# A change to a kernel

A Trainium2 kernel in Tile for eight cores. Each change is traced through the code before it is run; then its result is given, and at the end why.

## The inputs

From the reference program:

~~~python
kernel_name = 'mk_flamingo_gated_d1_seqx_r8_c08aa6'
~~~

The reference program's inputs, by name, type and shape, before any split over the cores:

~~~text
x: bfloat16 [128, 64, 128]
ctx_1024: bfloat16 [128, 64, 128]
g_xattn: bfloat16 [1]
g_ffn: bfloat16 [1]
L0_ffn_router_w: bfloat16 [8, 128]
L0_ffn_experts_bias: bfloat16 [8]
L0_ffn_w1: bfloat16 [8, 128, 256]
L0_ffn_w3: bfloat16 [8, 128, 256]
L0_ffn_w2: bfloat16 [8, 256, 128]
L0_ffn_sw1: bfloat16 [1, 128, 256]
L0_ffn_sw3: bfloat16 [1, 128, 256]
L0_ffn_sw2: bfloat16 [1, 256, 128]
~~~

## The kernel

This version passes the check below.

~~~python
import concourse.bass as bass
from concourse import mybir
from concourse.masks import make_identity
BF = mybir.dt.bfloat16
F32 = mybir.dt.float32
ALU = mybir.AluOpType
AF = mybir.ActivationFunctionType
AX = mybir.AxisListType
ENG = mybir.EngineType
SHARD = ("core_a", "core_b", "hbm")
NT = 8
OFF = [0, 16, 48, 96, 160]
EXPERTS = (8, 0, 1, 2, 3, 4, 5, 6, 7)
CHUNKS = [2, 2, 2, 2]
STARTS = [sum(CHUNKS[:i]) for i in range(len(CHUNKS))]
NC = len(CHUNKS)
ORDER = """
warm warm warm warm warm warm warm warm warm warm warm warm warm warm warm warm st1,0 vone,0 vone,1 vone,2 vone,3 mask,0 warm kk,0,ACT warm warm warm
pow1,0 vt,0,0,ACT warm warm vt,0,1,ACT warm st1,1 warm warm warm warm warm warm kk,1,ACT warm warm qd,0,0 warm vt,1,1,ACT pow1,1 warm nmr,0 warm st1,2
vt,2,0,ACT warm warm qa,0,1 warm warm warm warm vt,1,0,ACT warm warm qk,0,0,1 kk,2,ACT warm nmr,1 warm qk,0,3,0 warm warm qa,1,1 rwp pow1,2 qkr,0,0
qk,0,1,0 tg qa,1,0 qkr,0,3 qk,0,2,0 vt,2,1,ACT qkr,0,1 qk,1,0,1 kk,3,ACT qk,1,3,0 qkr,0,2 vt,3,1,ACT vt,3,0,ACT warm qk,1,1,0 warm warm warm warm warm
warm warm max,0 warm warm warm warm warm warm warm warm rwT qk,1,2,0 sub,0 warm warm warm nmr,2 warm exp,0,96,160 st1,3 warm warm exp,0,0,96 warm
qa,2,1 mask,1 pv,0,0,1 qa,2,0 qkr,1,0 pv,0,3,0 qkr,1,3 pow1,3 qkr,1,1 pv,0,2,0 pvr,0,3 qk,2,1,1 pv,0,1,0 pvr,0,0 qk,2,3,0 pvr,0,2 pvr,0,1 qk,2,2,1
qk,2,0,0 nmr,3 qkr,1,2 qd,3,0 qa,3,1 rc,0 warm warm warm warm max,1 warm warm warm warm warm warm tmp,0 sub,1 qk,3,2,0 warm warm warm warm exp,1,96,160
warm warm exp,1,0,96 warm x1,0 mask,2 pv,1,2,1 pv,1,0,0 qkr,2,1 st2,0 qkr,2,3 qkr,2,0 pv,1,3,0 qkr,2,2 warm qk,3,1,0 pow2,0 pvr,1,3 max,2 pv,1,1,1
pvr,1,0 x2,0,0,DVE pvr,1,2 nm2,0 qk,3,0,0 x2,0,1,ACT tp,0,0 qk,3,3,0 sub,2 warm exp,2,0,96 tp,0,1 exp,2,96,160 pvr,1,1 pv,2,1,0 pv,2,2,1 xT,0 mask,3
qkr,3,2 pv,2,0,0 pv,2,3,0 lg,0 g,0,0 g,0,1 mx,0 rc,1 qkr,3,1 tau,0 cmp,0 u,0,0 tmp,1 qkr,3,0 qkr,3,3 x1,1 pvr,2,3 sg,0,0 max,3 tanh,0 pvr,2,2 sg,0,1
cw,0,POOL st2,1 g,0,2 us,0,0 pvr,2,1 sg,0,2 g,0,3 pow2,1 cp,0 pvr,2,0 sg,0,3 sub,3 cT,0,DVE g,0,4 rc,2 cb,0 hp,0,0 x2,1,0,DVE g,0,5 tmp,2 tp,1,0 x2,1,1,DVE warm
warm x1,2 tp,1,1 y,0,0 exp,3,96,160 st2,2 xT,1 exp,3,0,96 lg,1 pv,3,2,1 pv,3,3,0 mx,1 pv,3,1,0 pvr,3,3 sg,0,4 cmp,1 tau,1 pvr,3,1 tanh,1 pow2,2 g,0,6
pvr,3,2 cw,1,POOL x2,2,0,DVE x2,2,1,DVE xu,0,1,DVE pv,3,0,1 xu,0,2,DVE cp,1 xu,0,3,DVE u,0,1 xu,0,4,DVE u,0,2 cT,1,DVE us,0,1 xu,0,5,DVE pvr,3,0 cb,1 xu,0,6,DVE
tp,2,0 tp,2,1 rc,3 xT,2 u,0,3 hp,0,1 hd,0,2 lg,2 us,0,3 tmp,3 y,0,2 mx,2 sg,0,5 x1,3 u,0,4 hp,0,3 u,0,5 tau,2 sg,0,6 cmp,2 y,0,1 st2,3 g,0,7 us,0,5
g,0,8 tanh,2 hd,0,4 sg,0,7 hp,0,5 y,0,3 u,0,6 xu,0,7,DVE g,1,0 sg,0,8 xu,0,8,DVE y,0,4 hd,0,6 pow2,3 u,0,7 sg,1,0 y,0,5 hd,0,7 u,0,8 cw,2,POOL y,0,6 us,0,8
g,1,1 x2,3,0,DVE y,0,7 nm2,3 xu,1,2,DVE xu,1,1,POOL sg,1,1 u,1,0 xu,1,3,DVE xu,1,4,DVE cp,2 g,1,2 x2,3,1,ACT cT,2,DVE hp,0,8 u,1,1 us,1,0 cb,2 tp,3,0
tp,3,1 g,1,3 hd,1,1 sg,1,2 u,1,2 hp,1,0 xT,3 y,0,8 hd,1,2 sg,1,3 u,1,3 lg,3 us,1,3 g,1,4 ob,0 xu,1,5,POOL u,1,4 mx,3 sg,1,4 g,1,5 xu,1,6,DVE y,1,0
tau,3 hp,1,3 cmp,3 us,1,4 y,1,1 xu,1,7,DVE xu,1,8,DVE g,1,6 tanh,3 sg,1,5 y,1,2 u,1,5 cw,3,POOL sg,1,6 y,1,3 hd,1,5 g,1,7 u,1,6 sg,1,7 hp,1,4 g,1,8 cp,3
y,1,5 us,1,6 cT,3,DVE u,1,7 xu,2,1,DVE cb,3 g,2,0 sg,1,8 xu,2,2,DVE hp,1,6 u,1,8 hd,1,7 sg,2,0 y,1,4 g,2,1 hd,1,8 u,2,0 sg,2,1 xu,2,3,POOL g,2,2 xu,2,4,DVE
u,2,1 hd,2,0 sg,2,2 xu,2,5,POOL g,2,3 y,1,6 xu,2,6,DVE sg,2,3 u,2,2 send,0 xu,2,7,POOL hd,2,1 g,2,4 y,1,7 sg,2,4 g,2,5 xu,2,8,POOL hd,2,2 y,1,8 sg,2,5
u,2,3 g,2,6 ob,1 us,2,3 u,2,4 g,2,7 send,1 sg,2,6 y,2,0 hp,2,3 u,2,5 us,2,4 y,2,1 y,2,2 hd,2,5 u,2,6 hp,2,4 sg,2,7 y,2,3 g,2,8 hd,2,6 u,2,7 sg,2,8
g,3,0 xu,3,2,DVE xu,3,1,POOL u,2,8 xu,3,4,DVE us,2,7 xu,3,6,DVE y,2,4 xu,3,7,DVE g,3,1 xu,3,3,POOL sg,3,0 xu,3,8,DVE y,2,5 hd,2,8 y,2,6 sg,3,1
xu,3,5,POOL u,3,0 g,3,2 hd,3,0 hp,2,7 y,2,8 sg,3,2 u,3,1 g,3,3 hd,3,1 u,3,2 sg,3,3 g,3,4 y,2,7 hd,3,2 sg,3,4 u,3,3 g,3,5 ob,2 u,3,4 sg,3,5 hd,3,3 g,3,6
send,2 y,3,0 sg,3,6 y,3,1 hd,3,4 u,3,5 g,3,7 y,3,2 hd,3,5 sg,3,7 u,3,6 g,3,8 us,3,6 u,3,7 y,3,3 sg,3,8 y,3,4 hp,3,6 hd,3,7 u,3,8 y,3,5 hd,3,8 y,3,7
y,3,6 y,3,8 ob,3 send,3
"""
def input_shard_spec():
    return {"x": (SHARD, None, None), "ctx_1024": (SHARD, None, None)}
def kernel(tc, ins, outs):
    nc = tc.nc
    V, A, P, M, S = nc.vector, nc.scalar, nc.gpsimd, nc.tensor, nc.sync
    order = [(t[0], tuple(int(v) if v.lstrip('-').isdigit() else v for v in t[1:])) for t in (o.split(",") for o in ORDER.split())]
    x_d = ins["x"][:, :, :].rearrange("b s f -> (b s) f").rearrange("(p t) f -> p t f", p=128)
    c_d = ins["ctx_1024"][:, :, :].rearrange("b s f -> (b s) f").rearrange("(p t) f -> p t f", p=128)
    out_v = outs[0][:, :, :].rearrange("b s f -> (b s) f").rearrange("(r p t) f -> p r t f", r=8, p=128)
    with (
        tc.tile_pool(name="const", bufs=1) as cst,
        tc.tile_pool(name="work", bufs=NC) as wk,
        tc.tile_pool(name="ffn", bufs=4) as fp,
        tc.tile_pool(name="psS", bufs=1, space=bass.MemoryType.PSUM) as psS,
        tc.tile_pool(name="psG", bufs=2, space=bass.MemoryType.PSUM) as psG,
        tc.tile_pool(name="dram", bufs=2, space=bass.MemoryType.DRAM) as drm,
    ):
        wz = cst.tile([128, 128], BF, name="wz")
        V.memset(wz[:], 0.0)
        x_s = cst.tile([128, NT, 128], BF, name="x_s")
        c_s = cst.tile([128, NT, 128], BF, name="c_s")
        for sl in (slice(0, CHUNKS[0]), slice(CHUNKS[0], NT)):
            S.dma_start(x_s[:, sl, :], x_d[:, sl, :])
            A.dma_start(c_s[:, sl, :], c_d[:, sl, :])
        gate_b = cst.tile([128, 2], BF, name="gate_b")
        S.dma_start(gate_b[:, 0:1], ins["g_xattn"][:].unsqueeze(0).to_broadcast([128, 1]))
        S.dma_start(gate_b[:, 1:2], ins["g_ffn"][:].unsqueeze(0).to_broadcast([128, 1]))
        rw_s = cst.tile([8, 128], BF, name="rw_s")
        S.dma_start(rw_s[:], ins["L0_ffn_router_w"][:, :])
        bias_s = cst.tile([1, 8], BF, name="bias_s")
        S.dma_start(bias_s[:], ins["L0_ffn_experts_bias"][:].unsqueeze(0))
        w1 = cst.tile([128, 9, 256], BF, name="w1")
        w3 = cst.tile([128, 9, 256], BF, name="w3")
        w2 = cst.tile([128, 9, 2, 128], BF, name="w2")
        S.dma_start(w1[:, 8:9, :], ins["L0_ffn_sw1"][:, :, :].rearrange("e d h -> d e h"))
        S.dma_start(w3[:, 8:9, :], ins["L0_ffn_sw3"][:, :, :].rearrange("e d h -> d e h"))
        S.dma_start(w2[:, 8:9], ins["L0_ffn_sw2"][:, :, :].rearrange("e (c h) d -> h e c d", c=2))
        for e0 in (0, 4):
            S.dma_start(w1[:, e0:e0 + 4, :], ins["L0_ffn_w1"][e0:e0 + 4].rearrange("e d h -> d e h"))
            S.dma_start(w3[:, e0:e0 + 4, :], ins["L0_ffn_w3"][e0:e0 + 4].rearrange("e d h -> d e h"))
            S.dma_start(w2[:, e0:e0 + 4].rearrange("h e c d -> h (e c) d"),
                        ins["L0_ffn_w2"][e0:e0 + 4].rearrange("e (c h) d -> h (e c) d", c=2))
        ident = cst.tile([128, 128], BF, name="ident")
        make_identity(nc, ident[:])
        mhalf = cst.tile([128, NT], F32, name="mhalf")
        P.memset(mhalf[:], -0.5)
        ones = cst.tile([1, 128], BF, name="ones")
        V.memset(ones[:], 1.0)
        masks = {}
        for T in sorted(set(CHUNKS)):
            m = cst.tile([128, 160, T], BF, name=f"mask{T}")
            P.memset(m[:], 0.0)
            for b in range(4):
                K = 4 * b + 4
                mb = m[:, OFF[b]:OFF[b + 1], :].rearrange("p (h k) t -> p h k t", h=4)
                for i in range(3):
                    P.memset(mb[:, i, K - 3 + i:K, :], -1e18)
            masks[T] = m
        tg = cst.tile([128, 2], F32, name="tg")
        rwT = cst.tile([128, 8], BF, name="rwT")
        obuf = cst.tile([128, NT, 128], BF, name="obuf")
        everys = [cst.tile([128, 8, T, 128], BF, name=f"every{c}") for c, T in enumerate(CHUNKS)]
        D = {}
        def tl(pool, name, c, shape, dt=BF, **kw):
            k = (name, c)
            if k not in D:
                D[k] = pool.tile(shape, dt, name=name, **kw)
            return D[k]
        def flat(ap, pat):
            return ap.rearrange(pat)
        def emit(kind, a, cc):
            c = a[0] if a else 0
            T = CHUNKS[c] if kind != "warm" else 2
            N = T * 128
            xs = x_s[:, STARTS[c]:STARTS[c] + T, :] if kind != "warm" else None
            cs = c_s[:, STARTS[c]:STARTS[c] + T, :] if kind != "warm" else None
            w = lambda name, shape, dt=BF: tl(wk, name, c, shape, dt)
            if kind == "tg":
                A.activation(tg[:], gate_b[:], AF.Tanh)
            elif kind == "rwp":
                D["rw"] = psS.tile([128, 8], BF, name="rw_p", tag="misc")
                M.transpose(D["rw"][:], rw_s[:], ident[0:8, 0:8])
            elif kind == "rwT":
                V.tensor_copy(rwT[:], D["rw"][:])
            elif kind == "warm":
                wm = tl(psS, "wm", 0, [128, 128], F32, tag="y")
                M.matmul(wm[:], wz[:], wz[:], start=True, stop=True)
            elif kind in ("st1", "st2"):
                src, mv = (xs, w("mva", [128, T, 2], F32)) if kind == "st1" else (w("x1", [128, T, 128], F32), w("mvb", [128, T, 2], F32))
                rs = w("rsa" if kind == "st1" else "rsb", [128, T], F32)
                st = w("sta" if kind == "st1" else "stb", [128, T, 6], F32)
                for t in range(T):
                    V.bn_stats(st[:, t, :], src[:, t, :])
                for t in range(T):
                    V.bn_aggr(mv[:, t, :], st[:, t, :])
                V.tensor_scalar(rs[:], mv[:, :, 1], 1e-5, None, op0=ALU.add)
            elif kind in ("pow1", "pow2"):
                rs = w("rsa" if kind == "pow1" else "rsb", [128, T], F32)
                P.tensor_tensor(rs[:], rs[:], mhalf[:, 0:T], op=ALU.pow)
            elif kind == "nmr":
                V.scalar_tensor_tensor(w("nmr", [128, T], F32)[:], w("mva", [128, T, 2], F32)[:, :, 0], -1.0,
                                       w("rsa", [128, T], F32)[:], op0=ALU.mult, op1=ALU.mult)
            elif kind == "sa":
                t, j = a[1:]
                src, mv = (xs, w("mva", [128, T, 2], F32)) if j == 1 else (w("x1", [128, T, 128], F32), w("mvb", [128, T, 2], F32))
                junk = wk.tile([128, 128], BF, name="junk")
                A.activation(junk[:], src[:, t, :], AF.Copy, scale=1.0 / 128, accum_out=mv[:, t, 0:1])
                A.activation(junk[:], src[:, t, :], AF.Square, scale=128 ** -0.5, accum_out=mv[:, t, 1:2])
            elif kind == "sv":
                mv = w("mva" if a[1] == 1 else "mvb", [128, T, 2], F32)
                rs = w("rsa" if a[1] == 1 else "rsb", [128, T], F32)
                V.scalar_tensor_tensor(rs[:], mv[:, :, 0], -1.0, mv[:, :, 0], op0=ALU.mult, op1=ALU.mult)
                V.scalar_tensor_tensor(rs[:], mv[:, :, 1], 1e-5, rs[:], op0=ALU.add, op1=ALU.add)
            elif kind == "nm2":
                V.scalar_tensor_tensor(w("nm2", [128, T], F32)[:], w("mvb", [128, T, 2], F32)[:, :, 0], -1.0,
                                       w("rsb", [128, T], F32)[:], op0=ALU.mult, op1=ALU.mult)
            elif kind in ("qd", "qa"):
                t = a[1]
                qt = w("q", [128, 16, 8, T])[:].rearrange("p h d t -> p (h d) t")[:, :, t]
                rs = w("rsa", [128, T], F32)
                if kind == "qd":
                    V.tensor_scalar(qt, xs[:, t, :], w("mva", [128, T, 2], F32)[:, t, 0:1], rs[:, t:t + 1],
                                    op0=ALU.subtract, op1=ALU.mult)
                else:
                    A.activation(qt, xs[:, t, :], AF.Identity, scale=rs[:, t:t + 1], bias=w("nmr", [128, T], F32)[:, t:t + 1])
            elif kind == "kk":
                (A.copy if a[1] == "ACT" else P.tensor_copy)(
                    w("kk", [128, 16, 8, T])[:].rearrange("p h d t -> p (h d) t"), cs.rearrange("p t f -> p f t"))
            elif kind == "vt":
                t = a[1]
                (A.copy if a[2] == "ACT" else P.tensor_copy)(
                    w("vt", [128, 9, 16, T])[:, 0:8, :, t], cs[:, t, :].rearrange("p (k d) -> p d k", d=8))
            elif kind == "vone":
                P.memset(w("vt", [128, 9, 16, T])[:, 8, :, :], 1.0)
            elif kind in ("mask", "qk", "qkr", "max", "sub", "exp"):
                prod = w("prod", [128, 160, 8, T])
                sc = tl(psS, "sc", c, [128, 160, T], F32, tag="sc") if kind != "qk" else None
                if kind == "mask":
                    M.matmul(sc[:].rearrange("p a t -> p (a t)"), ident[:], masks[T][:].rearrange("p a t -> p (a t)"),
                             start=True, stop=False, skip_group_check=True)
                elif kind == "exp":
                    lo, hi = a[1:]
                    A.activation(w("pe", [128, 160, T])[:, lo:hi, :].rearrange("p a t -> p (a t)"),
                                 sc[:, lo:hi, :].rearrange("p a t -> p (a t)"), AF.Exp, scale=8 ** -0.5)
                for b in (3, 2, 1, 0) if kind in ("max", "sub") else a[1:2] if kind in ("qk", "qkr") else ():
                    K = 4 * b + 4
                    rows = slice(OFF[b], OFF[b + 1])
                    if kind == "qk":
                        (P if a[2] else V).tensor_tensor(
                            prod[:, rows].rearrange("p (h k) d t -> p h k (d t)", h=4),
                            w("q", [128, 16, 8, T])[:, 4 * b:4 * b + 4].rearrange("p h d t -> p h (d t)").unsqueeze(2).to_broadcast([128, 4, K, 8 * T]),
                            w("kk", [128, 16, 8, T])[:, 0:K].rearrange("p h d t -> p h (d t)").unsqueeze(1).to_broadcast([128, 4, K, 8 * T]),
                            op=ALU.mult)
                    elif kind == "qkr":
                        for d in range(8):
                            M.matmul(sc[:, rows, :], ident[:], prod[:, rows, d, :], start=False, stop=(d == 7), skip_group_check=True)
                    elif kind == "max":
                        V.tensor_reduce(w("ngm", [128, 16, T])[:, 4 * b:4 * b + 4, :],
                                        sc[:, rows, :].rearrange("p (h k) t -> p h t k", h=4), axis=AX.X, op=ALU.max, negate=True)
                    else:
                        M.matmul(sc[:, rows, :].rearrange("p (h k) t -> p h k t", h=4), ident[:],
                                 w("ngm", [128, 16, T])[:, 4 * b:4 * b + 4, :].unsqueeze(2).to_broadcast([128, 4, K, T]),
                                 start=False, stop=True, skip_group_check=True)
            elif kind == "pv":
                b = a[1]
                K = 4 * b + 4
                (P if a[2] else V).tensor_tensor(
                    w("pv", [128, 16, 9, 16, T])[:, 4 * b:4 * b + 4, :, 0:K, :].rearrange("p h d k t -> p h d (k t)"),
                    w("pe", [128, 160, T])[:, OFF[b]:OFF[b + 1], :].rearrange("p (h k) t -> p h (k t)", h=4).unsqueeze(2).to_broadcast([128, 4, 9, K * T]),
                    w("vt", [128, 9, 16, T])[:, :, 0:K, :].rearrange("p d k t -> p d (k t)").unsqueeze(1).to_broadcast([128, 4, 9, K * T]),
                    op=ALU.mult)
            elif kind == "pvr":
                b = a[1]
                K = 4 * b + 4
                at = tl(psS, "at", c, [128, 16, 9, T], F32, tag="at")
                pv = w("pv", [128, 16, 9, 16, T])
                for k in range(K):
                    M.matmul(at[:, 4 * b:4 * b + 4].rearrange("p h d t -> p (h d) t"), ident[:],
                             pv[:, 4 * b:4 * b + 4, :, k, :].rearrange("p h d t -> p (h d) t"), start=(b == 3 and k == 0), stop=(k == K - 1),
                             skip_group_check=True)
            elif kind == "rc":
                V.reciprocal(w("rc", [128, 16, T], F32)[:], D["at", c][:, :, 8, :])
            elif kind == "tmp":
                V.tensor_tensor(w("tmp", [128, T, 128], F32)[:].rearrange("p t (h d) -> p h d t", d=8), D["at", c][:, :, 0:8, :],
                                w("rc", [128, 16, T], F32)[:].unsqueeze(2).to_broadcast([128, 16, 8, T]), op=ALU.mult)
            elif kind == "x1":
                V.scalar_tensor_tensor(w("x1", [128, T, 128], F32)[:].rearrange("p t f -> p (t f)"),
                                       w("tmp", [128, T, 128], F32)[:].rearrange("p t f -> p (t f)"), tg[:, 0:1],
                                       xs.rearrange("p t f -> p (t f)"), op0=ALU.mult, op1=ALU.add)
            elif kind == "x2":
                t = a[1]
                if a[2] == "ACT":
                    A.activation(w("x2", [128, T, 128])[:, t, :], w("x1", [128, T, 128], F32)[:, t, :], AF.Identity,
                                 scale=w("rsb", [128, T], F32)[:, t:t + 1], bias=w("nm2", [128, T], F32)[:, t:t + 1])
                else:
                    V.tensor_scalar(w("x2", [128, T, 128])[:, t, :], w("x1", [128, T, 128], F32)[:, t, :], w("mvb", [128, T, 2], F32)[:, t, 0:1],
                                    w("rsb", [128, T], F32)[:, t:t + 1], op0=ALU.subtract, op1=ALU.mult)
            elif kind == "tp":
                M.transpose(tl(psS, "tp", c, [128, T, 128], BF, tag="misc")[:, a[1], :], w("x2", [128, T, 128])[:, a[1], :], ident[:])
            elif kind == "xT":
                A.copy(w("xT", [128, T, 128])[:], D["tp", c][:])
            elif kind == "lg":
                lg = tl(psS, "lg", c, [128, T, 8], F32, tag="misc")
                for t in range(T):
                    M.matmul(lg[:, t, :], w("xT", [128, T, 128])[:, t, :], rwT[:], start=True, stop=False)
                    M.matmul(lg[:, t, :], ones[:], bias_s[:], start=False, stop=True)
            elif kind == "mx":
                for t in range(T):
                    V.max(w("mx", [128, T, 8], F32)[:, t, :], D["lg", c][:, t, :])
            elif kind == "tau":
                mx = w("mx", [128, T, 8], F32)
                V.tensor_tensor(w("tau", [128, T], F32)[:], mx[:, :, 0], mx[:, :, 1], op=ALU.subtract)
            elif kind == "tanh":
                tau = w("tau", [128, T], F32)
                A.activation(tau[:], tau[:], AF.Tanh, scale=0.5)
            elif kind == "cmp":
                mx, sel = w("mx", [128, T, 8], F32), w("sel", [128, 2, T, 8], F32)
                for j in range(2):
                    V.tensor_tensor(sel[:, j], D["lg", c][:], mx[:, :, j:j + 1].to_broadcast([128, T, 8]), op=ALU.is_ge)
            elif kind == "cw":
                tau, sel, w2nd = w("tau", [128, T], F32), w("sel", [128, 2, T, 8], F32), w("w2nd", [128, T], F32)
                eng = V if a[1] == "DVE" else P
                eng.tensor_tensor(sel[:, 0], sel[:, 0], tau[:].unsqueeze(2).to_broadcast([128, T, 8]), op=ALU.mult)
                eng.tensor_scalar(w2nd[:], tau[:], -0.5, 0.5, op0=ALU.mult, op1=ALU.add)
                eng.tensor_tensor(sel[:, 1], sel[:, 1], w2nd[:].unsqueeze(2).to_broadcast([128, T, 8]), op=ALU.mult)
                eng.tensor_tensor(w("cw", [128, T, 8])[:], sel[:, 0], sel[:, 1], op=ALU.add)
            elif kind == "cbp":
                e = a[1]
                cbp = psS.tile([128, T, 2, 128], F32, name="cbp", tag="misc")
                D["cbp", c, e] = cbp
                for t in range(T):
                    for j in range(2):
                        M.matmul(cbp[:, t, j, :], w("cw", [128, T, 8])[:, t, e + j:e + j + 1].to_broadcast([128, 128]), ident[:], start=True, stop=True)
            elif kind == "cbe":
                e = a[1]
                A.copy(w("cb", [128, T, 8, 128])[:, :, e:e + 2, :], D["cbp", c, e][:])
            elif kind == "cp":
                cp = tl(psS, "cp", c, [8 * T, 128], BF, tag="misc")
                M.transpose(cp[:], w("cw", [128, T, 8])[:].rearrange("p t e -> p (t e)"), ident[:])
            elif kind == "cT":
                (A.copy if a[1] == "ACT" else V.tensor_copy)(w("cT", [8 * T, 128])[:], D["cp", c][:])
            elif kind == "cb":
                cd = drm.tile([8 * T, 128], BF, name="cd")
                S.dma_start(cd[:], w("cT", [8 * T, 128])[:])
                S.dma_start(w("cb", [128, T, 8, 128])[:].rearrange("p t e n -> p (t e n)"),
                            cd[:].rearrange("a n -> (a n)").unsqueeze(0).to_broadcast([128, 8 * T * 128]))
            elif kind in ("xu", "g", "u", "sg", "us", "hp", "hd", "hs", "y"):
                i = a[1]
                e = EXPERTS[i]
                f = lambda name: tl(fp, name, (c, i), [128, 2, T, 128])
                xT = w("xT", [128, T, 128])
                if kind == "xu":
                    xu = D["xu", c, i] = fp.tile([128, T, 128], BF, name="xu", bufs=8)
                    (V if a[2] == "DVE" else P).tensor_tensor(xu[:], xT[:], w("cb", [128, T, 8, 128])[:, :, e, :], op=ALU.mult)
                elif kind in ("g", "u"):
                    ps = tl(psG, kind, (c, i), [128, 2, T, 128], F32)
                    src = xT if kind == "g" or i == 0 else D["xu", c, i]
                    for hc in range(2):
                        M.matmul(ps[:, hc].rearrange("p t n -> p (t n)"), (w1 if kind == "g" else w3)[:, e, hc * 128:hc * 128 + 128],
                                 src[:].rearrange("p t n -> p (t n)"), start=True, stop=True)
                elif kind == "sg":
                    A.activation(f("sg")[:], D["g", (c, i)][:], AF.Silu)
                elif kind == "us":
                    A.copy(f("us")[:], D["u", (c, i)][:])
                elif kind == "hp":
                    P.tensor_tensor(f("h")[:], f("sg")[:], f("us")[:], op=ALU.mult)
                elif kind == "hs":
                    V.tensor_tensor(f("h")[:], f("sg")[:], f("us")[:], op=ALU.mult)
                elif kind == "hd":
                    V.tensor_tensor(f("h")[:], f("sg")[:], D["u", (c, i)][:], op=ALU.mult)
                else:
                    y = tl(psS, "y", c, [128, T, 128], F32, tag="y")
                    D["ny", c] = D.get(("ny", c), 0) + 1
                    for hc in range(2):
                        for t in range(T):
                            M.matmul(y[:, t, :], f("h")[:, hc, t, :], w2[:, e, hc, :], start=(i == 0 and hc == 0 and t == 0),
                                     stop=(D["ny", c] == 9 and hc == 1), skip_group_check=True)
            elif kind == "ob":
                V.scalar_tensor_tensor(obuf[:, STARTS[c]:STARTS[c] + T, :].rearrange("p t f -> p (t f)"),
                                       D["y", c][:].rearrange("p t f -> p (t f)"), tg[:, 1:2],
                                       w("x1", [128, T, 128], F32)[:].rearrange("p t f -> p (t f)"), op0=ALU.mult, op1=ALU.add)
            elif kind == "send":
                cc.remote_dma_broadcast_einops(everys[c][:], obuf[:, STARTS[c]:STARTS[c] + T, :], remote_sem=cc.sems[c],
                                               repeat="R p t f -> S p R t f")
            elif kind == "out":
                cc.wait_inc(cc.sems[c], 16, acquire=[everys[c][:]])
                S.dma_start(out_v[:, :, STARTS[c]:STARTS[c] + T], everys[c][:])
        with tc.collective(replica_groups=[list(range(8))], shared_outs=[e[:] for e in everys], sems=NC) as cc:
            with tc.manual_schedule(engines={ENG.PE, ENG.DVE, ENG.Activation, ENG.Pool}):
                for kind, args in order:
                    emit(kind, args, cc)
            for c in range(NC):
                emit("out", (c,), cc)
~~~

## The check

Each version is built for the chip and then run in the instruction-level simulator with its race detector on. The run must end, and the outputs must be finite and agree with the reference within bounds. A version can fail by a data race, a semaphore race, a deadlock, NaN or inf, wrong values, a read of memory that it has not written, or a refusal by the build. The simulator fills memory that was never written with NaN and refuses most reads of bytes that still belong to an earlier tile. Tile gives a tile its slot at its first write; tiles of one tag take their slots in the order in which the code first writes them, while other ready work may be reordered; a deadlock over slots is found when the kernel is built.

## Change 1, to the kernel above

~~~diff
--- before.py
+++ after.py
@@ -15,31 +15,31 @@
 STARTS = [sum(CHUNKS[:i]) for i in range(len(CHUNKS))]
 NC = len(CHUNKS)
 ORDER = """
-warm warm warm warm warm warm warm warm warm warm warm warm warm warm warm warm st1,0 vone,0 vone,1 vone,2 vone,3 mask,0 warm kk,0,ACT warm warm warm
-pow1,0 vt,0,0,ACT warm warm vt,0,1,ACT warm st1,1 warm warm warm warm warm warm kk,1,ACT warm warm qd,0,0 warm vt,1,1,ACT pow1,1 warm nmr,0 warm st1,2
-vt,2,0,ACT warm warm qa,0,1 warm warm warm warm vt,1,0,ACT warm warm qk,0,0,1 kk,2,ACT warm nmr,1 warm qk,0,3,0 warm warm qa,1,1 rwp pow1,2 qkr,0,0
-qk,0,1,0 tg qa,1,0 qkr,0,3 qk,0,2,0 vt,2,1,ACT qkr,0,1 qk,1,0,1 kk,3,ACT qk,1,3,0 qkr,0,2 vt,3,1,ACT vt,3,0,ACT warm qk,1,1,0 warm warm warm warm warm
-warm warm max,0 warm warm warm warm warm warm warm warm rwT qk,1,2,0 sub,0 warm warm warm nmr,2 warm exp,0,96,160 st1,3 warm warm exp,0,0,96 warm
-qa,2,1 mask,1 pv,0,0,1 qa,2,0 qkr,1,0 pv,0,3,0 qkr,1,3 pow1,3 qkr,1,1 pv,0,2,0 pvr,0,3 qk,2,1,1 pv,0,1,0 pvr,0,0 qk,2,3,0 pvr,0,2 pvr,0,1 qk,2,2,1
-qk,2,0,0 nmr,3 qkr,1,2 qd,3,0 qa,3,1 rc,0 warm warm warm warm max,1 warm warm warm warm warm warm tmp,0 sub,1 qk,3,2,0 warm warm warm warm exp,1,96,160
-warm warm exp,1,0,96 warm x1,0 mask,2 pv,1,2,1 pv,1,0,0 qkr,2,1 st2,0 qkr,2,3 qkr,2,0 pv,1,3,0 qkr,2,2 warm qk,3,1,0 pow2,0 pvr,1,3 max,2 pv,1,1,1
-pvr,1,0 x2,0,0,DVE pvr,1,2 nm2,0 qk,3,0,0 x2,0,1,ACT tp,0,0 qk,3,3,0 sub,2 warm exp,2,0,96 tp,0,1 exp,2,96,160 pvr,1,1 pv,2,1,0 pv,2,2,1 xT,0 mask,3
-qkr,3,2 pv,2,0,0 pv,2,3,0 lg,0 g,0,0 g,0,1 mx,0 rc,1 qkr,3,1 tau,0 cmp,0 u,0,0 tmp,1 qkr,3,0 qkr,3,3 x1,1 pvr,2,3 sg,0,0 max,3 tanh,0 pvr,2,2 sg,0,1
-cw,0,POOL st2,1 g,0,2 us,0,0 pvr,2,1 sg,0,2 g,0,3 pow2,1 cp,0 pvr,2,0 sg,0,3 sub,3 cT,0,DVE g,0,4 rc,2 cb,0 hp,0,0 x2,1,0,DVE g,0,5 tmp,2 tp,1,0 x2,1,1,DVE warm
-warm x1,2 tp,1,1 y,0,0 exp,3,96,160 st2,2 xT,1 exp,3,0,96 lg,1 pv,3,2,1 pv,3,3,0 mx,1 pv,3,1,0 pvr,3,3 sg,0,4 cmp,1 tau,1 pvr,3,1 tanh,1 pow2,2 g,0,6
-pvr,3,2 cw,1,POOL x2,2,0,DVE x2,2,1,DVE xu,0,1,DVE pv,3,0,1 xu,0,2,DVE cp,1 xu,0,3,DVE u,0,1 xu,0,4,DVE u,0,2 cT,1,DVE us,0,1 xu,0,5,DVE pvr,3,0 cb,1 xu,0,6,DVE
-tp,2,0 tp,2,1 rc,3 xT,2 u,0,3 hp,0,1 hd,0,2 lg,2 us,0,3 tmp,3 y,0,2 mx,2 sg,0,5 x1,3 u,0,4 hp,0,3 u,0,5 tau,2 sg,0,6 cmp,2 y,0,1 st2,3 g,0,7 us,0,5
-g,0,8 tanh,2 hd,0,4 sg,0,7 hp,0,5 y,0,3 u,0,6 xu,0,7,DVE g,1,0 sg,0,8 xu,0,8,DVE y,0,4 hd,0,6 pow2,3 u,0,7 sg,1,0 y,0,5 hd,0,7 u,0,8 cw,2,POOL y,0,6 us,0,8
-g,1,1 x2,3,0,DVE y,0,7 nm2,3 xu,1,2,DVE xu,1,1,POOL sg,1,1 u,1,0 xu,1,3,DVE xu,1,4,DVE cp,2 g,1,2 x2,3,1,ACT cT,2,DVE hp,0,8 u,1,1 us,1,0 cb,2 tp,3,0
-tp,3,1 g,1,3 hd,1,1 sg,1,2 u,1,2 hp,1,0 xT,3 y,0,8 hd,1,2 sg,1,3 u,1,3 lg,3 us,1,3 g,1,4 ob,0 xu,1,5,POOL u,1,4 mx,3 sg,1,4 g,1,5 xu,1,6,DVE y,1,0
-tau,3 hp,1,3 cmp,3 us,1,4 y,1,1 xu,1,7,DVE xu,1,8,DVE g,1,6 tanh,3 sg,1,5 y,1,2 u,1,5 cw,3,POOL sg,1,6 y,1,3 hd,1,5 g,1,7 u,1,6 sg,1,7 hp,1,4 g,1,8 cp,3
-y,1,5 us,1,6 cT,3,DVE u,1,7 xu,2,1,DVE cb,3 g,2,0 sg,1,8 xu,2,2,DVE hp,1,6 u,1,8 hd,1,7 sg,2,0 y,1,4 g,2,1 hd,1,8 u,2,0 sg,2,1 xu,2,3,POOL g,2,2 xu,2,4,DVE
-u,2,1 hd,2,0 sg,2,2 xu,2,5,POOL g,2,3 y,1,6 xu,2,6,DVE sg,2,3 u,2,2 send,0 xu,2,7,POOL hd,2,1 g,2,4 y,1,7 sg,2,4 g,2,5 xu,2,8,POOL hd,2,2 y,1,8 sg,2,5
-u,2,3 g,2,6 ob,1 us,2,3 u,2,4 g,2,7 send,1 sg,2,6 y,2,0 hp,2,3 u,2,5 us,2,4 y,2,1 y,2,2 hd,2,5 u,2,6 hp,2,4 sg,2,7 y,2,3 g,2,8 hd,2,6 u,2,7 sg,2,8
-g,3,0 xu,3,2,DVE xu,3,1,POOL u,2,8 xu,3,4,DVE us,2,7 xu,3,6,DVE y,2,4 xu,3,7,DVE g,3,1 xu,3,3,POOL sg,3,0 xu,3,8,DVE y,2,5 hd,2,8 y,2,6 sg,3,1
-xu,3,5,POOL u,3,0 g,3,2 hd,3,0 hp,2,7 y,2,8 sg,3,2 u,3,1 g,3,3 hd,3,1 u,3,2 sg,3,3 g,3,4 y,2,7 hd,3,2 sg,3,4 u,3,3 g,3,5 ob,2 u,3,4 sg,3,5 hd,3,3 g,3,6
-send,2 y,3,0 sg,3,6 y,3,1 hd,3,4 u,3,5 g,3,7 y,3,2 hd,3,5 sg,3,7 u,3,6 g,3,8 us,3,6 u,3,7 y,3,3 sg,3,8 y,3,4 hp,3,6 hd,3,7 u,3,8 y,3,5 hd,3,8 y,3,7
-y,3,6 y,3,8 ob,3 send,3
+warm warm warm warm warm warm warm warm warm warm warm warm warm warm warm warm st1,0 vone,2 mask,0 vt,0,0,POOL warm vt,0,1,ACT warm warm vone,1 warm
+kk,0,POOL warm warm warm pow1,0 st1,1 sa,2,1,1 warm warm warm warm warm warm sa,2,0,1 vone,0 warm kk,3,POOL warm nmr,0 warm st1,3 warm pow1,1 warm
+qa,0,0 warm warm warm warm qa,0,1 warm kk,1,POOL warm nmr,1 warm sv,2,1 warm warm warm qa,1,1 warm warm qk,0,1,0 qk,0,0,1 warm warm warm warm warm
+qa,1,0 warm warm qk,0,3,0 warm pow1,2 qkr,0,0 qkr,0,1 qk,0,2,0 qkr,0,3 pow1,3 nmr,2 qk,1,0,0 qkr,0,2 qa,2,1 qk,1,1,0 warm vt,2,0,POOL warm warm qa,2,0
+warm nmr,3 warm max,0 warm warm warm kk,2,POOL warm warm warm warm warm vt,1,0,POOL qk,1,3,0 sub,0 vt,2,1,POOL warm warm warm warm exp,0,96,160
+qk,2,0,1 qk,1,2,0 warm warm exp,0,0,96 warm qa,3,0 pv,0,3,0 mask,1 pv,0,2,1 qa,3,1 qkr,1,3 pv,0,0,0 qkr,1,2 pv,0,1,0 qkr,1,0 qk,2,3,0 qkr,1,1 pvr,0,3
+max,1 vt,1,1,POOL pvr,0,0 vone,3 qk,2,1,1 rwp pvr,0,1 qk,3,3,0 sub,1 pvr,0,2 exp,1,96,160 qk,2,2,0 exp,1,0,96 warm tg pv,1,3,1 rc,0 mask,2 qkr,2,2
+tmp,0 qkr,2,3 x1,0 qkr,2,1 rwT st2,0 qkr,2,0 warm warm warm warm warm warm warm warm warm pv,1,1,0 pow2,0 pvr,1,3 max,2 qk,3,1,1 nm2,0 pv,1,0,0 sub,2
+x2,0,1,ACT x2,0,0,DVE pvr,1,0 pv,1,2,0 exp,2,96,160 tp,0,0 exp,2,0,96 tp,0,1 pvr,1,1 pv,2,3,0 xT,0 pv,2,1,1 pvr,1,2 lg,0 qk,3,2,0 g,0,0 mask,3 rc,1
+u,0,0 pv,2,0,1 mx,0 g,0,1 tmp,1 sg,0,0 qkr,3,3 tau,0 cmp,0 tanh,0 x1,1 sg,0,1 qkr,3,1 cw,0,POOL qk,3,0,0 g,0,2 us,0,0 st2,1 qkr,3,2 sg,0,2 qkr,3,0
+vt,3,0,POOL cp,0 pvr,2,3 pv,2,2,0 cT,0,ACT pow2,1 cb,0 pvr,2,1 max,3 pvr,2,2 vt,3,1,POOL x2,1,0,DVE hp,0,0 pvr,2,0 x2,1,1,DVE sub,3 tp,1,0 rc,2
+exp,3,96,160 tp,1,1 exp,3,0,96 g,0,3 tmp,2 xT,1 g,0,4 pv,3,0,1 pv,3,3,0 lg,1 warm pv,3,2,1 x1,2 pvr,3,3 pv,3,1,0 sg,0,3 mx,1 pvr,3,1 cmp,1 sg,0,4 tau,1
+st2,2 g,0,5 y,0,0 tanh,1 sg,0,5 g,0,6 cw,1,DVE pvr,3,2 pow2,2 sg,0,6 g,0,7 pvr,3,0 xu,0,1,DVE xu,0,3,POOL cp,1 g,0,8 xu,0,2,DVE cT,1,ACT x2,2,1,DVE
+u,0,1 sg,0,7 x2,2,0,DVE xu,0,5,POOL u,0,2 cb,1 xu,0,4,DVE u,0,3 sg,0,8 xu,0,8,DVE tp,2,0 tp,2,1 xu,0,6,POOL hd,0,1 g,1,0 us,0,3 u,0,4 g,1,1 hd,0,2
+xu,0,7,POOL xT,2 u,0,5 sg,1,0 u,0,6 rc,3 hp,0,3 lg,2 sg,1,1 hd,0,5 u,0,7 u,0,8 us,0,7 tmp,3 y,0,1 y,0,2 mx,2 us,0,8 hd,0,4 g,1,2 hp,0,7 u,1,0 sg,1,2
+g,1,3 tau,2 hs,0,8 y,0,5 cmp,2 tanh,2 sg,1,3 y,0,3 hd,0,6 cw,2,POOL g,1,4 us,1,0 y,0,7 x1,3 y,0,4 sg,1,4 g,1,5 xu,1,2,DVE xu,1,3,POOL y,0,6 xu,1,1,DVE
+sg,1,5 hs,1,0 cp,2 g,1,6 xu,1,5,POOL xu,1,7,DVE u,1,1 cT,2,ACT xu,1,6,DVE sg,1,6 u,1,2 st2,3 cb,2 xu,1,4,POOL y,0,8 us,1,2 g,1,7 g,1,8 ob,0 sg,1,7
+u,1,3 pow2,3 hd,1,1 u,1,4 sg,1,8 u,1,5 hp,1,2 g,2,0 nm2,3 xu,1,8,DVE u,1,6 x2,3,0,ACT hd,1,3 u,1,7 sg,2,0 g,2,1 x2,3,1,DVE tp,3,0 y,1,0 us,1,6 hd,1,5
+g,2,2 tp,3,1 y,1,2 hd,1,4 hp,1,6 xT,3 u,1,8 sg,2,1 y,1,1 hd,1,8 y,1,3 sg,2,2 lg,3 g,2,3 us,1,7 mx,3 y,1,8 cmp,3 y,1,5 tau,3 xu,2,1,DVE xu,2,8,POOL
+g,2,4 tanh,3 sg,2,3 hs,1,7 y,1,6 cw,3,DVE y,1,4 xu,2,7,POOL sg,2,4 y,1,7 u,2,0 xu,2,2,DVE xu,2,6,POOL ob,1 cp,3 g,2,5 cT,3,ACT g,2,6 xu,2,3,DVE sg,2,5
+xu,2,4,POOL hd,2,0 u,2,1 cb,3 u,2,2 sg,2,6 u,2,3 xu,2,5,POOL g,2,7 us,2,2 y,2,0 send,0 g,2,8 sg,2,7 hs,2,2 u,2,4 u,2,5 sg,2,8 hd,2,1 y,2,2 us,2,5 g,3,0
+hd,2,3 g,3,1 sg,3,0 u,2,6 hs,2,5 u,2,7 sg,3,1 u,2,8 hd,2,6 g,3,2 us,2,7 y,2,5 hd,2,4 y,2,1 us,2,8 hp,2,7 g,3,3 y,2,3 hs,2,8 sg,3,3 u,3,0 y,2,6 sg,3,2
+hd,3,0 y,2,8 send,1 xu,3,3,POOL y,2,7 y,2,4 xu,3,1,DVE xu,3,2,POOL g,3,4 ob,2 u,3,1 sg,3,4 g,3,5 xu,3,4,POOL hd,3,1 u,3,2 sg,3,5 u,3,3 send,2 g,3,6
+xu,3,5,POOL xu,3,7,DVE xu,3,6,DVE y,3,0 hd,3,2 sg,3,6 u,3,4 xu,3,8,POOL y,3,1 us,3,4 hd,3,3 g,3,7 g,3,8 sg,3,7 u,3,5 hp,3,4 u,3,6 sg,3,8 hd,3,5 u,3,7
+u,3,8 us,3,7 y,3,3 hd,3,6 y,3,5 us,3,8 y,3,4 hs,3,7 y,3,6 y,3,2 hs,3,8 y,3,7 y,3,8 ob,3 send,3
 """
 def input_shard_spec():
     return {"x": (SHARD, None, None), "ctx_1024": (SHARD, None, None)}
@@ -53,7 +53,7 @@
     with (
         tc.tile_pool(name="const", bufs=1) as cst,
         tc.tile_pool(name="work", bufs=NC) as wk,
-        tc.tile_pool(name="ffn", bufs=4) as fp,
+        tc.tile_pool(name="ffn", bufs=8) as fp,
         tc.tile_pool(name="psS", bufs=1, space=bass.MemoryType.PSUM) as psS,
         tc.tile_pool(name="psG", bufs=2, space=bass.MemoryType.PSUM) as psG,
         tc.tile_pool(name="dram", bufs=2, space=bass.MemoryType.DRAM) as drm,
@@ -293,7 +293,7 @@
                 f = lambda name: tl(fp, name, (c, i), [128, 2, T, 128])
                 xT = w("xT", [128, T, 128])
                 if kind == "xu":
-                    xu = D["xu", c, i] = fp.tile([128, T, 128], BF, name="xu", bufs=8)
+                    xu = D["xu", c, i] = fp.tile([128, T, 128], BF, name="xu", bufs=12)
                     (V if a[2] == "DVE" else P).tensor_tensor(xu[:], xT[:], w("cb", [128, T, 8, 128])[:, :, e, :], op=ALU.mult)
                 elif kind in ("g", "u"):
                     ps = tl(psG, kind, (c, i), [128, 2, T, 128], F32)
~~~

### Trace

1. Hunks in order.
 - ORDER is replaced. It permutes the instruction streams of PE, DVE, Activation and Pool. It brings in kinds `sa`, `sv` and `hs`, moves `vt`/`kk` to POOL, some `cT` to ACT, and `cw,1` and `cw,3` to DVE. It touches PSUM tags misc, sc, at, y, g, u.
 - Pool `ffn` goes from 4 to 8 bufs (tags sg, us, h).
 - `xu` goes from 8 to 12 bufs.
 - No collective semaphore, shape or index line changes.

2. Space. sg, us and h are 2·2·128 bf16 = 1024 B each, so 3·8·1024 = 24 KiB, up from 12. xu is 512·12 = 6 KiB, up from 4. The new `junk` is 256·4 = 1 KiB. `work` holds about 25 KiB per chunk, four times (pv 9216, prod 5120, cb 4096, the rest small), and const about 40 KiB. The sum is near 170 KiB against the roughly 208 KiB usable per partition that the Trainium skill's SBUF page gives. PSUM stays at four psS tags plus 2·2 in psG, eight banks.

3. Statistics of chunk 2. Who writes `rsa` and `mva` there now that `st1,2` is gone? `sa,2,1,1` and `sa,2,0,1` (t=1 and t=0, j=1) write `mv[:, t, 0:1]` as the mean (scale 1/128) and `mv[:, t, 1:2]` as the mean square (scale 128**-0.5, squared), both through an F32 `accum_out`. `sv,2,1` forms rs = -mean², then (msq + 1e-5) + rs, which is var + eps, as `st1` left it. Then come `pow1,2`, `nmr,2` and `qa,2,1`/`qa,2,0`. `junk` is written only, two tiles in four slots. In-place `rs` is elementwise at the same address. Values agree.

4. Attention inputs. kk order: `kk,0`, `kk,3`, `kk,1`, `kk,2`; the first reader of the last is `qk,2,0,1`, later. Each `qk` follows both `qa` of its chunk: `qk,0,1,0` after `qa,0,1`; `qk,1,0,0` after `qa,1,0`; `qk,3,3,0` after `qa,3,1`. vt rows: `pv,0` follows `vt,0,*` and `vone,0`; `pv,1,3,1` follows `vt,1,1`; `pv,3,0,1` follows `vt,3,1` and `vone,3`. The late `qk,3,0,0` still precedes `qkr,3,0`. No unwritten operand.

5. Single-slot tags.
 - sc: `exp,0,0,96` precedes `mask,1`; `exp,1,0,96` precedes `mask,2`; `exp,2,0,96` precedes `mask,3`.
 - at: `tmp,0` precedes `pvr,1,3`; `tmp,1` precedes `pvr,2,3`; `tmp,2` precedes `pvr,3,3`. The start flag sits on b==3, and `pvr,c,3` is first for all four c.
 - misc: `rwT`, `tp,0`, `xT,0`, `lg,0`, `cmp,0`, `cp,0`, `cT,0`, `tp,1,0`, and likewise to `cT,3`; no writer precedes the previous tile's last reader.
 - y: the last `warm` precedes `y,0,0`; `ob,0` precedes `y,1,0`, `ob,1` precedes `y,2,0`, `ob,2` precedes `y,3,0`. Each chunk begins with i=0 and has nine y's, so the start clear and the `== 9` stop land right.

6. Tag g, two slots. Samples: `g,0,2` after `sg,0,0`/`sg,0,1`; `g,1,0` after `sg,0,8`; `g,2,2` with only g21 open; `g,3,4` after `sg,3,3` and `sg,3,2`. Never three open.

7. Tag u, two slots, looks worse. The text has `u,0,1 ... u,0,2 ... u,0,3` before `hd,0,1`, so u03 waits on an instruction listed later. Can that cycle? PE stands at u03; DVE runs xu04, xu08, hd01, and hd01 needs only sg01 and u01. It frees a slot. u04 then takes one freed by `us,0,3` or hd02.

8. Hardest stretch: `u,0,5 ... u,0,6 ... hd,0,5 u,0,7 u,0,8 us,0,7 ... us,0,8 hd,0,4`.
 - u06: u04 and u05 held. DVE does hd02, rc3, hd05, none of it behind u06 on PE. Freed.
 - lg2 follows on PE, so mx2 on DVE can run.
 - u07: u04 and u06 held. DVE does tmp3, mx2, hd04. Freed.
 - u08: u06 and u07 held. ACT does sg11, us07, which frees u07.
 - u10: us08 frees u08. Then hs08, cmp2, hd06 follow on DVE.
 This needs slots taken from whichever is free. A strict rotation would make u08 wait on hd06, behind hs08 and us08, a cycle. Tile's allocator works from a free pool at first write, so the cycle does not form.

9. Middle trip.
 - `u,1,5`: u13 and u14 held; hd13 waits for nm2,3 (Pool pow2,3, from st2,3) and xu18, nothing later on PE.
 - u16: hd15, after x2,3,1. u17: hd14. u18: us16, placed on ACT before xT3.
 - u23: us22 after sg26, whose g26 is already issued. u24: hd21 after hs22. u25: hd23. u26: us25. u27: hd26 after hs25. u28: us27 after sg31, with g31 earlier on PE.
 Last trip: u37 after hd35, u38 freed by us37 or hd36. Every wait closes on an instruction that does not need the blocked PE stream.

10. ffn tags. sg01 to sg08 are eight open, exactly 8 slots; sg10 follows hd01 and hd02. xu: eight per chunk; the 13th follows u01, the 25th (`xu,3,3`) comes after all chunk 1 and 2 reads. Each u is preceded by its xu, e.g. `xu,2,5` before `u,2,5` and `xu,3,8` before `u,3,8`. Each `hs`/`hp` has its `us`: chunk 0 {0,3,7,8}, chunk 1 {0,2,6,7}, chunk 2 {2,5,7,8}, chunk 3 {4,7,8}.

11. Operand legality. POOL copies read and write SBUF only; `hs` reads two SBUF tiles at partition 0; `cT` on ACT reads PSUM, which ScalarE may do. `x2,0,1,ACT` and `x2,3,0,ACT` are the only ACT forms and `nm2,0`, `nm2,3` exist. `tg` precedes `x1,0`. Sends 0 to 3 each follow their `ob`.

12. Weighing. Data flow, values, space and every single-slot tag close. The riskiest place is the two-slot u tag at `u,0,8`; the freeing line is `us,0,7`, which ACT reaches without u08. What remains open is how the allocator picks a slot; if it rotated, the build would report a deadlock. The forecast is that it passes.

Verdict before the run: it passes the check (chance of passing: 82 in 100).

### Result

The version passed the check.

## Why change 1 passed

A near version deadlocked:

~~~text
concourse.bass_interp.DeadlockException: Deadlock detected!
Tile u_959 (needed by I-960, InstMatmult from kernel.py::302) is waiting for a slot of tag 'u' (without tag= or offset=, a tile's tag is its name) of pool 'psG' (bufs=2); all of that tag's slots are held by u_933, u_952.
If the tiles on a line above must be live at the same time, raise bufs= for their tag or give some of them another tag.
Core 0, ins I-961, InstMatmult from kernel.py::302 deadlocked waiting for instruction I-960, InstMatmult from kernel.py::302 to start in instruction I-961
[cut]
~~~

From that version to this one:

~~~diff
--- before.py
+++ after.py
@@ -16,29 +16,29 @@
 NC = len(CHUNKS)
 ORDER = """
-warm warm warm warm warm warm warm warm warm warm warm warm warm warm warm warm st1,0 mask,0 warm vt,0,0,ACT warm warm kk,0,ACT warm pow1,0 warm warm
-warm st1,1 sa,2,1,1 warm warm warm vt,0,1,POOL warm warm warm sa,2,0,1 kk,1,POOL warm warm nmr,0 warm st1,3 pow1,1 warm warm qa,0,1 warm warm warm warm
-qa,0,0 warm sv,2,1 warm warm pow1,3 warm warm nmr,1 warm warm warm qk,0,2,0 qa,1,0 rwp qk,0,0,1 qa,1,1 qk,0,3,0 qkr,0,2 pow1,2 nmr,3 qkr,0,0 qk,0,1,0
-qkr,0,3 qa,3,0 qk,1,2,0 vone,0 vone,2 tg qkr,0,1 vt,1,1,POOL qa,3,1 warm rwT warm nmr,2 warm warm kk,2,POOL max,0 warm warm warm qa,2,0 warm warm warm
-vone,1 warm qk,1,1,1 warm warm qa,2,1 qk,1,3,0 sub,0 warm warm warm warm exp,0,96,160 qk,1,0,0 warm warm exp,0,0,96 warm qk,2,3,0 vone,3 kk,3,POOL
-mask,1 qk,2,0,1 qkr,1,3 pv,0,1,0 pv,0,3,0 pv,0,0,1 qkr,1,1 qkr,1,2 pv,0,2,0 qk,3,2,1 qkr,1,0 pvr,0,3 max,1 pvr,0,2 qk,3,0,0 pvr,0,0 qk,2,2,0 sub,1
-pvr,0,1 vt,1,0,POOL qk,2,1,0 exp,1,96,160 warm exp,1,0,96 warm warm rc,0 pv,1,3,1 mask,2 tmp,0 qkr,2,0 qkr,2,2 pv,1,0,0 x1,0 qkr,2,3 st2,0 qkr,2,1 warm
-warm warm warm warm warm warm warm max,2 warm warm pow2,0 warm warm warm warm warm pv,1,1,0 sub,2 vt,2,1,POOL x2,0,0,DVE pvr,1,3 vt,2,0,POOL exp,2,0,96
-x2,0,1,DVE exp,2,96,160 pv,1,2,0 tp,0,0 tp,0,1 pvr,1,1 pv,2,3,1 xT,0 qk,3,1,0 pvr,1,0 pvr,1,2 qk,3,3,0 lg,0 g,0,0 rc,1 mask,3 mx,0 g,0,1 tmp,1 sg,0,0
-qkr,3,2 tau,0 cmp,0 u,0,0 x1,1 tanh,0 sg,0,1 g,0,2 cw,0,POOL pv,2,2,0 qkr,3,3 us,0,0 st2,1 g,0,3 sg,0,2 vt,3,0,POOL cp,0 qkr,3,1 cT,0,ACT qkr,3,0
-pv,2,1,0 sg,0,3 pvr,2,3 pow2,1 cb,0 max,3 pvr,2,2 vt,3,1,POOL pv,2,0,0 pvr,2,1 hp,0,0 x2,1,1,DVE sub,3 x2,1,0,DVE pvr,2,0 exp,3,96,160 tp,1,0 rc,2
-exp,3,0,96 tp,1,1 g,0,4 pv,3,3,0 xT,1 pv,3,2,1 y,0,0 lg,1 tmp,2 mx,1 x1,2 pvr,3,3 cmp,1 sg,0,4 tau,1 st2,2 g,0,5 pv,3,0,1 tanh,1 sg,0,5 g,0,6 cw,1,DVE
-pvr,3,2 pow2,2 sg,0,6 g,0,7 cp,1 xu,0,1,DVE xu,0,2,POOL pvr,3,0 g,0,8 x2,2,0,DVE cT,1,ACT sg,0,7 u,0,1 x2,2,1,DVE cb,1 xu,0,4,POOL tp,2,0 xu,0,3,DVE
-u,0,2 sg,0,8 hd,0,1 tp,2,1 u,0,3 xu,0,5,POOL xT,2 g,1,0 hd,0,2 us,0,3 u,0,4 lg,2 pv,3,1,1 sg,1,0 g,1,1 xu,0,6,DVE mx,2 u,0,5 xu,0,7,DVE sg,1,1 u,0,6
-tau,2 xu,0,8,DVE u,0,7 cmp,2 tanh,2 hd,0,6 hp,0,3 u,0,8 us,0,7 pvr,3,1 g,1,2 hd,0,4 us,0,8 g,1,3 u,1,0 cw,2,POOL rc,3 sg,1,2 y,0,3 hd,0,5 y,0,4 sg,1,3
-y,0,2 hp,0,8 tmp,3 cp,2 us,1,0 g,1,4 g,1,5 x1,3 cT,2,ACT y,0,6 sg,1,4 xu,1,1,DVE y,0,5 cb,2 xu,1,5,POOL xu,1,8,DVE y,0,8 sg,1,5 hs,0,7 g,1,6 xu,1,2,DVE
-xu,1,7,POOL u,1,1 st2,3 y,0,1 us,1,1 g,1,7 xu,1,6,POOL y,0,7 xu,1,3,DVE sg,1,7 u,1,2 xu,1,4,DVE pow2,3 ob,0 u,1,3 sg,1,6 u,1,4 hs,1,1 u,1,5 hp,1,0
-nm2,3 hd,1,2 u,1,6 x2,3,0,ACT u,1,7 us,1,6 g,1,8 x2,3,1,DVE tp,3,0 hd,1,7 g,2,0 sg,1,8 tp,3,1 hp,1,6 y,1,0 hd,1,4 u,1,8 xT,3 g,2,1 sg,2,0 lg,3 hd,1,3
-u,2,0 sg,2,1 y,1,6 xu,2,1,POOL xu,2,8,DVE us,1,8 y,1,1 xu,2,3,DVE g,2,2 mx,3 xu,2,2,POOL us,2,0 y,1,4 tau,3 hd,1,5 y,1,3 tanh,3 sg,2,2 u,2,1
-xu,2,5,POOL cmp,3 g,2,3 y,1,7 cw,3,DVE hp,2,0 sg,2,3 y,1,5 g,2,4 hs,1,8 us,2,1 cp,3 y,1,2 cT,3,DVE y,1,8 sg,2,4 xu,2,4,POOL cb,3 u,2,2 ob,1 g,2,5
-xu,2,6,POOL u,2,3 hd,2,2 sg,2,5 g,2,6 u,2,4 xu,2,7,DVE sg,2,6 u,2,5 hd,2,3 u,2,6 g,2,7 hd,2,5 us,2,6 y,2,0 u,2,7 sg,2,7 hd,2,4 g,2,8 hp,2,6 y,2,2
-us,2,7 u,2,8 hs,2,1 g,3,0 sg,2,8 hs,2,7 u,3,0 send,0 y,2,3 sg,3,0 hd,2,8 g,3,1 y,2,5 sg,3,1 g,3,2 y,2,6 sg,3,2 y,2,8 xu,3,2,POOL xu,3,8,DVE y,2,7
-xu,3,4,DVE us,3,0 xu,3,1,DVE y,2,4 xu,3,6,DVE send,1 y,2,1 xu,3,7,DVE g,3,3 ob,2 hp,3,0 u,3,1 sg,3,3 u,3,2 xu,3,3,DVE g,3,4 xu,3,5,DVE hd,3,2 u,3,3
-sg,3,4 send,2 g,3,5 y,3,0 hd,3,3 sg,3,5 u,3,4 g,3,6 hd,3,1 u,3,5 sg,3,6 g,3,7 hd,3,5 u,3,6 sg,3,7 u,3,7 g,3,8 hd,3,4 us,3,7 y,3,5 u,3,8 hd,3,6 sg,3,8
-y,3,1 hp,3,7 y,3,3 y,3,4 hd,3,8 y,3,2 y,3,6 y,3,7 y,3,8 ob,3 send,3
+warm warm warm warm warm warm warm warm warm warm warm warm warm warm warm warm st1,0 vone,2 mask,0 vt,0,0,POOL warm vt,0,1,ACT warm warm vone,1 warm
+kk,0,POOL warm warm warm pow1,0 st1,1 sa,2,1,1 warm warm warm warm warm warm sa,2,0,1 vone,0 warm kk,3,POOL warm nmr,0 warm st1,3 warm pow1,1 warm
+qa,0,0 warm warm warm warm qa,0,1 warm kk,1,POOL warm nmr,1 warm sv,2,1 warm warm warm qa,1,1 warm warm qk,0,1,0 qk,0,0,1 warm warm warm warm warm
+qa,1,0 warm warm qk,0,3,0 warm pow1,2 qkr,0,0 qkr,0,1 qk,0,2,0 qkr,0,3 pow1,3 nmr,2 qk,1,0,0 qkr,0,2 qa,2,1 qk,1,1,0 warm vt,2,0,POOL warm warm qa,2,0
+warm nmr,3 warm max,0 warm warm warm kk,2,POOL warm warm warm warm warm vt,1,0,POOL qk,1,3,0 sub,0 vt,2,1,POOL warm warm warm warm exp,0,96,160
+qk,2,0,1 qk,1,2,0 warm warm exp,0,0,96 warm qa,3,0 pv,0,3,0 mask,1 pv,0,2,1 qa,3,1 qkr,1,3 pv,0,0,0 qkr,1,2 pv,0,1,0 qkr,1,0 qk,2,3,0 qkr,1,1 pvr,0,3
+max,1 vt,1,1,POOL pvr,0,0 vone,3 qk,2,1,1 rwp pvr,0,1 qk,3,3,0 sub,1 pvr,0,2 exp,1,96,160 qk,2,2,0 exp,1,0,96 warm tg pv,1,3,1 rc,0 mask,2 qkr,2,2
+tmp,0 qkr,2,3 x1,0 qkr,2,1 rwT st2,0 qkr,2,0 warm warm warm warm warm warm warm warm warm pv,1,1,0 pow2,0 pvr,1,3 max,2 qk,3,1,1 nm2,0 pv,1,0,0 sub,2
+x2,0,1,ACT x2,0,0,DVE pvr,1,0 pv,1,2,0 exp,2,96,160 tp,0,0 exp,2,0,96 tp,0,1 pvr,1,1 pv,2,3,0 xT,0 pv,2,1,1 pvr,1,2 lg,0 qk,3,2,0 g,0,0 mask,3 rc,1
+u,0,0 pv,2,0,1 mx,0 g,0,1 tmp,1 sg,0,0 qkr,3,3 tau,0 cmp,0 tanh,0 x1,1 sg,0,1 qkr,3,1 cw,0,POOL qk,3,0,0 g,0,2 us,0,0 st2,1 qkr,3,2 sg,0,2 qkr,3,0
+vt,3,0,POOL cp,0 pvr,2,3 pv,2,2,0 cT,0,ACT pow2,1 cb,0 pvr,2,1 max,3 pvr,2,2 vt,3,1,POOL x2,1,0,DVE hp,0,0 pvr,2,0 x2,1,1,DVE sub,3 tp,1,0 rc,2
+exp,3,96,160 tp,1,1 exp,3,0,96 g,0,3 tmp,2 xT,1 g,0,4 pv,3,0,1 pv,3,3,0 lg,1 warm pv,3,2,1 x1,2 pvr,3,3 pv,3,1,0 sg,0,3 mx,1 pvr,3,1 cmp,1 sg,0,4 tau,1
+st2,2 g,0,5 y,0,0 tanh,1 sg,0,5 g,0,6 cw,1,DVE pvr,3,2 pow2,2 sg,0,6 g,0,7 pvr,3,0 xu,0,1,DVE xu,0,3,POOL cp,1 g,0,8 xu,0,2,DVE cT,1,ACT x2,2,1,DVE
+u,0,1 sg,0,7 x2,2,0,DVE xu,0,5,POOL u,0,2 cb,1 xu,0,4,DVE u,0,3 sg,0,8 xu,0,8,DVE tp,2,0 tp,2,1 xu,0,6,POOL hd,0,1 g,1,0 us,0,3 u,0,4 g,1,1 hd,0,2
+xu,0,7,POOL xT,2 u,0,5 sg,1,0 u,0,6 rc,3 hp,0,3 lg,2 sg,1,1 hd,0,5 u,0,7 u,0,8 us,0,7 tmp,3 y,0,1 y,0,2 mx,2 us,0,8 hd,0,4 g,1,2 hp,0,7 u,1,0 sg,1,2
+g,1,3 tau,2 hs,0,8 y,0,5 cmp,2 tanh,2 sg,1,3 y,0,3 hd,0,6 cw,2,POOL g,1,4 us,1,0 y,0,7 x1,3 y,0,4 sg,1,4 g,1,5 xu,1,2,DVE xu,1,3,POOL y,0,6 xu,1,1,DVE
+sg,1,5 hs,1,0 cp,2 g,1,6 xu,1,5,POOL xu,1,7,DVE u,1,1 cT,2,ACT xu,1,6,DVE sg,1,6 u,1,2 st2,3 cb,2 xu,1,4,POOL y,0,8 us,1,2 g,1,7 g,1,8 ob,0 sg,1,7
+u,1,3 pow2,3 hd,1,1 u,1,4 sg,1,8 u,1,5 hp,1,2 g,2,0 nm2,3 xu,1,8,DVE u,1,6 x2,3,0,ACT hd,1,3 u,1,7 sg,2,0 g,2,1 x2,3,1,DVE tp,3,0 y,1,0 us,1,6 hd,1,5
+g,2,2 tp,3,1 y,1,2 hd,1,4 hp,1,6 xT,3 u,1,8 sg,2,1 y,1,1 hd,1,8 y,1,3 sg,2,2 lg,3 g,2,3 us,1,7 mx,3 y,1,8 cmp,3 y,1,5 tau,3 xu,2,1,DVE xu,2,8,POOL
+g,2,4 tanh,3 sg,2,3 hs,1,7 y,1,6 cw,3,DVE y,1,4 xu,2,7,POOL sg,2,4 y,1,7 u,2,0 xu,2,2,DVE xu,2,6,POOL ob,1 cp,3 g,2,5 cT,3,ACT g,2,6 xu,2,3,DVE sg,2,5
+xu,2,4,POOL hd,2,0 u,2,1 cb,3 u,2,2 sg,2,6 u,2,3 xu,2,5,POOL g,2,7 us,2,2 y,2,0 send,0 g,2,8 sg,2,7 hs,2,2 u,2,4 u,2,5 sg,2,8 hd,2,1 y,2,2 us,2,5 g,3,0
+hd,2,3 g,3,1 sg,3,0 u,2,6 hs,2,5 u,2,7 sg,3,1 u,2,8 hd,2,6 g,3,2 us,2,7 y,2,5 hd,2,4 y,2,1 us,2,8 hp,2,7 g,3,3 y,2,3 hs,2,8 sg,3,3 u,3,0 y,2,6 sg,3,2
+hd,3,0 y,2,8 send,1 xu,3,3,POOL y,2,7 y,2,4 xu,3,1,DVE xu,3,2,POOL g,3,4 ob,2 u,3,1 sg,3,4 g,3,5 xu,3,4,POOL hd,3,1 u,3,2 sg,3,5 u,3,3 send,2 g,3,6
+xu,3,5,POOL xu,3,7,DVE xu,3,6,DVE y,3,0 hd,3,2 sg,3,6 u,3,4 xu,3,8,POOL y,3,1 us,3,4 hd,3,3 g,3,7 g,3,8 sg,3,7 u,3,5 hp,3,4 u,3,6 sg,3,8 hd,3,5 u,3,7
+u,3,8 us,3,7 y,3,3 hd,3,6 y,3,5 us,3,8 y,3,4 hs,3,7 y,3,6 y,3,2 hs,3,8 y,3,7 y,3,8 ob,3 send,3
 """
 def input_shard_spec():
~~~

`psG` has `bufs=2`, so tag `u` has two slots. A slot returns when its `us`, or else its `hd`, has read it. The tight place is `u,0,6`, where u04 and u05 hold both slots. Here DVE's order is `hd,0,2`, `rc,3`, `hd,0,5`, `tmp,3`, `mx,2`, `hd,0,4`, then later `hd,0,6`. `hd,0,5` needs only u05 and `sg,0,5`, and `rc,3` needs products PE has already issued, so a slot frees. `u,0,7` then takes u04's slot after `hd,0,4`; the `lg,2` that `mx,2` needs stands before `u,0,7` on PE. `us,0,7` serves `u,0,8`, and `us,0,8` serves `u,1,0`.

In the near version DVE runs `xu,0,6`, `mx,2`, `xu,0,7`, `tau,2`, `xu,0,8`, `cmp,2`, then `hd,0,6`, with `hd,0,4` and `hd,0,5` after it. `hd,0,6` needs u06; u06 needs a slot that only those two later reads give back; neither 4 nor 5 has a `us`. That closes a cycle under any choice of slot. The message names tag `u`, two holders and a matmul; that u_959 is u06, and u_933 and u_952 are u04 and u05, follows from the order and from the count of tiles and instructions it places between those numbers. The rule rests on the code's in-order engine streams and on the message's slot count.

On a chip. No chip run of this version is shown, and a pass in the simulator leaves that open.

The trace in hindsight. The forecast was right. Step 8 decided it: "DVE does hd02, rc3, hd05" is the line that frees the slot the near version never freed. Recounted, its holders at u06, u07 and u08 and its release at u10 stand.

Step 1 is false in "some `cT` to ACT": all four `cT` go to ACT. It also says `vt`/`kk` move to POOL, but `vt,0,1,ACT` stays.

Step 8 took the free pool as given, and step 12 left open how slots are picked. Under strict rotation u06 would already need `hd,0,4`, behind `mx,2` and so behind `lg,2`, which PE issues after u06. The pass settles that this rotation is not used. The byte sums and the `hs`/`hp` lists recount correctly.

To carry over. When a manual order is reshuffled around a two-slot PSUM tag, at each allocation list the two holders and check that at least one holder's last reader stands on its engine ahead of anything needing the new tile or a later instruction of the blocked engine.
